# A change to a kernel

A Trainium2 kernel in Tile for eight cores. Each change is traced through the code before it is run; then its result is given, and at the end why.

## The inputs

From the reference program:

~~~python
kernel_name = 'mk_prb_d1_jaxref_r4_b132f3'
~~~

The reference program's inputs, by name, type and shape, before any split over the cores:

~~~text
L0_attn_x: bfloat16 [4, 2048, 256]
L0_attn_Wq: bfloat16 [256, 1024]
L0_attn_bq: bfloat16 [1024]
L0_attn_Wk: bfloat16 [256, 1024]
L0_attn_bk: bfloat16 [1024]
L0_attn_Wv: bfloat16 [256, 1024]
L0_attn_bv: bfloat16 [1024]
L0_attn_Wo: bfloat16 [1024, 256]
L0_attn_bo: bfloat16 [256]
L0_ffn_Wq: bfloat16 [256, 256]
L0_ffn_routers: bfloat16 [255, 256]
L0_ffn_leaf_keys: bfloat16 [256, 256]
L0_ffn_leaf_values: bfloat16 [256, 256]
L0_ffn_Wout_w: bfloat16 [256, 256]
L0_ffn_Wout_b: bfloat16 [256]
~~~

## The kernel

This version passes the check below.

~~~python
import concourse.bass as bass
import concourse.tile as tile
from concourse import mybir
from concourse.libnrt import get_dma_mask_from_physical, logical_to_physical_core_id
BF = mybir.dt.bfloat16
F32 = mybir.dt.float32
ACTF = mybir.ActivationFunctionType
ALU = mybir.AluOpType
EPS_LN = 1e-5
EPS_DEN = 1e-6
E1 = 2.718281828459045
NCH = 8
NARM = 128
GROUPS = [(0, 2), (2, 4), (4, 5), (5, 6), (6, 7), (7, 8)]
def input_shard_spec():
    return {"L0_attn_x": (("core_a", "core_b"), "hbm", None)}
def _peer(arm, rank):
    base = arm.logical - arm.logical % 8
    phys = logical_to_physical_core_id(base + rank, arm.node_id_4)
    return phys % 8, arm.pa.rid, get_dma_mask_from_physical(int(arm) % 128, phys)
def kernel(tc, ins, outs):
    nc = tc.nc
    x = ins["L0_attn_x"]
    out = outs[0]
    outv = out.rearrange("b (h c p) f -> (b h) p c f", h=2, c=NCH, p=128)
    row = lambda b: b.rearrange("(o n) -> o n", o=1)
    with (
        tc.sbuf_pool(name="sb", bufs=1) as sb,
        tc.sbuf_pool(name="wk", bufs=3) as wk,
        tc.manual_schedule(),
    ):
        X = sb.tile([128, NCH, 256], BF, name="X")
        xv = x.rearrange("b (c p) f -> p (b c) f", p=128)
        W = {n: sb.tile([128, 2, 1024], BF, name="W" + n) for n in "kvq"}
        R = {n: sb.tile([128, 1024], BF, name="R" + n) for n in "kv"}
        R["q"] = R["k"]
        brow = {n: sb.tile([1, 1024], BF, name="brow" + n) for n in "kv"}
        brow["q"] = brow["k"]
        Wo = sb.tile([128, 8, 256], BF, name="Wo")
        FWq = sb.tile([128, 2, 256], BF, name="FWq")
        RT_n = sb.tile([128, 2, 256], BF, name="RT_n")
        LV = sb.tile([128, 2, 256], BF, name="LV")
        WO2 = sb.tile([128, 2, 256], BF, name="WO2")
        b1 = sb.tile([128, 256], BF, name="b1")
        b2 = sb.tile([128, 256], BF, name="b2")
        ident = sb.tile([128, 128], BF, name="ident")
        mask = sb.tile([128, 2, 4, 128], BF, name="mask")
        neg1 = sb.tile([128, 1], F32, name="neg1")
        epsln = sb.tile([128, 1], F32, name="epsln")
        junk = sb.tile([128, 1], F32, name="junk")
        Rst = sb.tile([128, 8, 65], BF, name="Rst")
        XN = sb.tile([128, NCH, 256], BF, name="XN")
        Vx = sb.tile([128, NCH, 16, 65], BF, name="Vx")
        nc.sync.dma_start(out=X[:, 0:2, :], in_=xv[:, 0:2, :])
        nc.scalar.dma_start(out=X[:, 2:4, :], in_=xv[:, 2:4, :])
        nc.sync.dma_start(out=X[:, 4:6, :], in_=xv[:, 4:6, :])
        nc.scalar.dma_start(out=X[:, 6:8, :], in_=xv[:, 6:8, :])
        nc.vector.memset(neg1[:], -1.0)
        nc.vector.memset(epsln[:], EPS_LN / (E1 * E1))
        nc.vector.memset(XN[:, :, 0:1], 1.0)
        nc.vector.memset(RT_n[:, 1, :], 0.0)
        nc.scalar.activation(out=junk[:], in_=epsln[:], func=ACTF.Sqrt, bias=epsln[:])
        nc.gpsimd.memset(ident[:], 1.0)
        nc.gpsimd.affine_select(out=ident[:], in_=ident[:], pattern=[[1, 128]], compare_op=ALU.is_equal,
                                fill=0.0, base=0, channel_multiplier=-1)
        kv = lambda w: w.rearrange("(k p) n -> p k n", p=128)
        def load_w(n, eng):
            w, b = ins["L0_attn_W" + n], ins["L0_attn_b" + n]
            eng.dma_start(out=W[n][:], in_=kv(w))
            eng.dma_start(out=R[n][:], in_=w[0:1, :].to_broadcast([128, 1024]))
            eng.dma_start(out=brow[n][:], in_=row(b))
        wkd = ins["L0_attn_Wk"]
        for h in range(2):
            hs = slice(h * 512, (h + 1) * 512)
            nc.sync.dma_start(out=W["k"][:, :, hs], in_=kv(wkd)[:, :, hs])
            nc.sync.dma_start(out=R["k"][:, hs], in_=wkd[0:1, hs].to_broadcast([128, 512]))
            if h == 0:
                nc.sync.dma_start(out=brow["k"][:], in_=row(ins["L0_attn_bk"]))
        rt = ins["L0_ffn_routers"]
        nc.gpsimd.dma_start(out=RT_n[:, 0, :], in_=rt[0:128, :])
        nc.gpsimd.dma_start(out=RT_n[0:127, 1, :], in_=rt[128:255, :])
        nc.gpsimd.dma_start(out=LV[:], in_=kv(ins["L0_ffn_leaf_values"]))
        nc.gpsimd.dma_start(out=WO2[:], in_=kv(ins["L0_ffn_Wout_w"]))
        nc.gpsimd.dma_start(out=FWq[:], in_=kv(ins["L0_ffn_Wq"]))
        nc.gpsimd.memset(Rst[:], 0.0)
        nc.gpsimd.memset(Vx[:, :, :, 64:65], 1.0)
        load_w("v", nc.sync)
        nc.sync.dma_start(out=b1[:], in_=row(ins["L0_attn_bo"]).to_broadcast([128, 256]))
        nc.sync.dma_start(out=b2[:], in_=row(ins["L0_ffn_Wout_b"]).to_broadcast([128, 256]))
        nc.sync.dma_start(out=Wo[:], in_=ins["L0_attn_Wo"].rearrange("(t p) n -> p t n", p=128))
        land = [sb.tile([128, 8, b - a, 256], BF, name=f"land{g}") for g, (a, b) in enumerate(GROUPS)]
        with tc.collective(replica_groups=[list(range(8))],
                           shared_outs=[Rst[:]] + [l[:] for l in land], sems=1 + len(GROUPS)) as cc:
            p8_cm = tc.psum_pool(name="p8", bufs=1)
            p8 = p8_cm.__enter__()
            free = list(range(8))
            held = {}
            def bank(shape, dt, name, at=None, hold=False):
                if at is None:
                    at = free.pop(0)
                    if not hold:
                        free.append(at)
                t = p8.tile(shape, dt, name=name, tag=f"b{at}")
                if hold:
                    held[id(t)] = at
                return t
            xnT = sb.tile([128, 2, 1024], BF, name="xnT")
            st6 = sb.tile([128, NCH, 6], F32, name="st6")
            mv = sb.tile([128, NCH, 2], F32, name="mv")
            rs = sb.tile([128, NCH], F32, name="rs")
            def warm(n):
                pw = bank([128, 512], F32, "warm")
                for i in range(n):
                    nc.tensor.matmul(pw[:, 0:128], lhsT=ident[:], rhs=ident[:], start=True, stop=True)
            def ln_a(h):
                cr = range(4 * h, 4 * h + 4)
                for c in cr:
                    nc.vector.bn_stats(out=st6[:, c, :], in_=X[:, c, :])
                    if c % 4:
                        nc.vector.bn_aggr(out=mv[:, c - 1, :], in_=st6[:, c - 1, :])
                nc.vector.bn_aggr(out=mv[:, 4 * h + 3, :], in_=st6[:, 4 * h + 3, :])
                nc.scalar.activation(out=rs[:, 4 * h:4 * h + 4], in_=mv[:, 4 * h:4 * h + 4, 1], func=ACTF.Sqrt,
                                     bias=epsln[:], scale=1.0 / (E1 * E1))
            def ln_b(h):
                h0 = 4 * h
                nc.vector.reciprocal(rs[:, h0:h0 + 4], rs[:, h0:h0 + 4])
                for c in range(h0, h0 + 4):
                    nc.vector.tensor_scalar(out=XN[:, c, 1:256], in0=X[:, c, 1:256], scalar1=mv[:, c, 0:1],
                                            scalar2=rs[:, c:c + 1], op0=ALU.subtract, op1=ALU.mult)
            def ln_c(q):
                ptx = bank([128, 2, 2, 128], BF, "ptx")
                for ci in range(2):
                    for k in range(2):
                        nc.tensor.transpose(ptx[:, k, ci, :], XN[:, 2 * q + ci, k * 128:(k + 1) * 128], ident[:])
                dst = xnT[:, :, q * 256:(q + 1) * 256]
                src = ptx[:].rearrange("p k c t -> p k (c t)")
                if q >= 2:
                    nc.vector.tensor_copy(dst, src)
                else:
                    nc.scalar.copy(dst, src)
                if q == 1:
                    nc.scalar.activation(out=junk[:], in_=neg1[:], func=ACTF.Exp, bias=neg1[:])
            ff = {}
            G = sb.tile([128, 2, 256], BF, name="G")
            P = sb.tile([128, 2, 256], BF, name="P")
            def transpose_w(src):
                p = bank([128, 2, 2, 128], BF, "pw", hold=True)
                for k in range(2):
                    for m in range(2):
                        nc.tensor.transpose(p[:, k, m, :], src[:, m, k * 128:(k + 1) * 128], ident[:])
                return p
            def evac_w(p, name):
                d = sb.tile([128, 2, 256], BF, name=name)
                nc.scalar.copy(d[:], p[:].rearrange("p k m n -> p k (m n)"))
                free.append(held.pop(id(p)))
                return d
            def prep_w(n, eng, h0=0, h1=1024):
                w = h1 - h0
                eng.tensor_tensor(out=W[n][:, :, h0:h1], in0=W[n][:, :, h0:h1],
                                  in1=R[n][:, h0:h1].unsqueeze(1).to_broadcast([128, 2, w]), op=ALU.subtract)
                eng.tensor_scalar(
                    out=W[n][0:1, 0, h0:h1], in0=brow[n][:, h0:h1], scalar1=0.0 if n == "v" else 1.0, scalar2=E1,
                    op0=ALU.add, op1=ALU.mult)
            fq = sb.tile([128, 2, 256], BF, name="fq")
            f0 = sb.tile([128, 2], F32, name="f0")
            warm(36)
            wtr = [transpose_w(RT_n), transpose_w(LV)]
            warm(8)
            ln_a(0)
            ln_a(1)
            ln_b(0)
            ln_b(1)
            for q in range(4):
                ln_c(q)
                if q == 1:
                    wtr.append(transpose_w(WO2))
            prep_w("k", nc.gpsimd, 0, 256)
            prep_w("k", nc.gpsimd, 256, 512)
            prep_w("k", nc.gpsimd, 512, 1024)
            load_w("q", nc.sync)
            nc.vector.tensor_copy(f0[:], FWq[:, :, 0])
            for k in range(2):
                nc.vector.tensor_scalar(out=fq[:, k, :], in0=FWq[:, k, :], scalar1=f0[:, k:k + 1], scalar2=None,
                                        op0=ALU.subtract)
            prep_w("v", nc.gpsimd)
            prep_w("q", nc.gpsimd)
            bs = sb.tile([128, 256], F32, name="bs")
            nc.gpsimd.tensor_tensor(out=bs[:], in0=b1[:], in1=b2[:], op=ALU.add)
            nc.gpsimd.tensor_scalar_mul(bs[:], bs[:], 1.0 / 128)
            nc.gpsimd.memset(mask[:], 1.0)
            nc.gpsimd.affine_select(out=mask[:], in_=mask[:], pattern=[[0, 2], [0, 4], [1, 128]], compare_op=ALU.is_ge,
                                    fill=0.0, base=0, channel_multiplier=-1)
            cs = lambda c: slice(c * 128, (c + 1) * 128)
            KT = sb.tile([128, 8, 1024], BF, name="KT")
            QT = sb.tile([128, 8, 1024], BF, name="QT")
            def proj(w, dst, t):
                for half in range(2):
                    hs = slice(half * 512, (half + 1) * 512)
                    ps = bank([128, 512], F32, "psj")
                    for k in range(2):
                        nc.tensor.matmul(ps[:], lhsT=w[:, k, t * 128:(t + 1) * 128], rhs=xnT[:, k, hs],
                                         start=(k == 0), stop=(k == 1))
                    e = wk.tile([128, 512], BF, name="e")
                    nc.scalar.activation(out=e[:], in_=ps[:], func=ACTF.Exp, scale=1.0 / E1)
                    nc.vector.scalar_tensor_tensor(out=dst[:, t, hs], in0=e[:], scalar=E1, in1=ps[:],
                                                   op0=ALU.min, op1=ALU.max)
            def ffn_g2():
                pg = bank([128, 2, 256], F32, "pg")
                for cb in range(2):
                    for k in range(2):
                        nc.tensor.matmul(pg[:, cb, :], lhsT=fq[:, k, cb * 128:(cb + 1) * 128], rhs=ff["rtT"][:, k, :],
                                         start=(k == 0), stop=(k == 1))
                nc.vector.tensor_copy(G[:], pg[:])
            lvs = sb.tile([128, 2, 2, 128], BF, name="lvs")
            def ffn_p1():
                pair = ff["lvT"][:].rearrange("p k (n two) -> p k n two", two=2)
                nc.gpsimd.tensor_tensor(out=lvs[:, :, 0, :], in0=pair[:, :, :, 1], in1=pair[:, :, :, 0], op=ALU.add)
                nc.gpsimd.tensor_tensor(out=lvs[:, :, 1, :], in0=pair[:, :, :, 1], in1=pair[:, :, :, 0], op=ALU.subtract)
            def ffn_p2():
                pp = bank([128, 2, 256], F32, "pp")
                for mb in range(2):
                    for k in range(2):
                        nc.tensor.matmul(pp[:, mb, :], lhsT=lvs[:, k, mb, :], rhs=ff["woT"][:, k, :],
                                         start=(k == 0), stop=(k == 1))
                nc.vector.scalar_tensor_tensor(out=P[:, 0, :], in0=pp[:, 0, :], scalar=1.0 / 256, in1=bs[:],
                                               op0=ALU.mult, op1=ALU.add)
                nc.vector.tensor_scalar_mul(P[:, 1, :], pp[:, 1, :], 1.0 / 256)
            T = sb.tile([128, NCH, 128], F32, name="T")
            t7T = sb.tile([128, 1024], BF, name="t7T")
            def gates(h):
                pz = bank([128, 4, 128], F32, "pz")
                for ci in range(4):
                    c = 4 * h + ci
                    for k in range(2):
                        nc.tensor.matmul(pz[:, ci, 0:127], lhsT=xnT[:, k, cs(c)], rhs=G[:, k, 0:127],
                                         start=(k == 0), stop=(k == 1))
                nc.scalar.activation(out=T[:, 4 * h:4 * h + 4, 0:127], in_=pz[:, :, 0:127], func=ACTF.Tanh,
                                     scale=0.5 / E1)
            def gates7(h):
                hs = slice(h * 512, (h + 1) * 512)
                pz = bank([128, 512], F32, "pz7")
                for k in range(2):
                    nc.tensor.matmul(pz[:], lhsT=G[:, k, 127:255], rhs=xnT[:, k, hs], start=(k == 0), stop=(k == 1))
                nc.scalar.activation(out=t7T[:, hs], in_=pz[:], func=ACTF.Tanh, scale=0.5 / E1)
            lp = [sb.tile([128, NCH, 1 << l], BF, name=f"lp{l}") for l in range(8)]
            nc.gpsimd.memset(lp[0][:], 1.0)
            tm = sb.tile([128, NCH, 64], F32, name="tm")
            def tree(l):
                n = 1 << l
                nv = lp[l + 1][:].rearrange("p c (n two) -> p c n two", two=2)
                tl = T[:, :, n - 1:2 * n - 1]
                m = tm[:, :, 0:n]
                nc.gpsimd.tensor_tensor(out=m, in0=tl, in1=lp[l][:], op=ALU.mult)
                nc.gpsimd.tensor_tensor(out=nv[:, :, :, 1], in0=lp[l][:], in1=m, op=ALU.add)
                nc.gpsimd.tensor_tensor(out=nv[:, :, :, 0], in0=lp[l][:], in1=m, op=ALU.subtract)
            lpT = sb.tile([128, 2, 1024], BF, name="lpT")
            def lptr(h):
                hs = slice(h * 512, (h + 1) * 512)
                pl = bank([128, 4, 128], BF, "pl")
                for ci in range(4):
                    nc.tensor.transpose(pl[:, ci, :], lp[7][:, 4 * h + ci, :], ident[:])
                nc.scalar.copy(lpT[:, 0, hs], pl[:].rearrange("p c t -> p (c t)"))
                nc.gpsimd.tensor_tensor(out=lpT[:, 1, hs], in0=t7T[:, hs], in1=lpT[:, 0, hs], op=ALU.mult)
            Sb = sb.tile([128, NCH, 8, 65], BF, name="Sb")
            Sf = [sb.tile([128, 8, 65], F32, name=f"Sf{i}") for i in range(5)]
            KTOK = {}
            def ktr(c):
                ptk = bank([128, 8, 128], BF, "ptk")
                for t in range(8):
                    nc.tensor.transpose(ptk[:, t, :], KT[:, t, cs(c)], ident[:])
                kt = wk.tile([128, 8, 128], BF, name="kt")
                if c in (0, 7):
                    nc.vector.tensor_copy(kt[:], ptk[:])
                else:
                    nc.scalar.copy(kt[:], ptk[:])
                KTOK[c] = kt
            def vproj(c):
                for half in range(2):
                    ps = bank([128, 512], F32, "psv")
                    for k in range(2):
                        nc.tensor.matmul(ps[:], lhsT=xnT[:, k, cs(c)], rhs=W["v"][:, k, half * 512:(half + 1) * 512],
                                         start=(k == 0), stop=(k == 1))
                    vsrc, vdst = ps[:].rearrange("p (h e) -> p h e", e=64), Vx[:, c, 8 * half:8 * half + 8, 0:64]
                    if c in (2, 4, 6):
                        nc.vector.tensor_scalar_mul(vdst, vsrc, 1.0 / E1)
                    else:
                        nc.scalar.mul(vdst, vsrc, 1.0 / E1)
            def state(c):
                kt = KTOK.pop(c)
                for a in range(2):
                    asl = slice(4 * a, 4 * a + 4)
                    ps = bank([128, 4, 65], F32, "pst")
                    for p in range(4):
                        t = 4 * a + p
                        for par in range(2):
                            nc.tensor.matmul(ps[par * 64:(par + 1) * 64, p, :],
                                             lhsT=kt[:, t, par * 64:(par + 1) * 64],
                                             rhs=Vx[:, c, 2 * t + par, :], start=True, stop=True)
                    cur = Sf[c % 5][:, asl] if c < NCH - 1 else Sb[:, c, asl]
                    if c == 0:
                        nc.vector.tensor_copy(cur, ps[:])
                    else:
                        nc.vector.tensor_tensor(out=cur, in0=ps[:], in1=Sf[(c - 1) % 5][:, asl], op=ALU.add)
                if c < NCH - 2:
                    nc.gpsimd.tensor_copy(Sb[:, c, :, :], Sf[c % 5][:])
            def kp(t):
                proj(W["k"], KT, t)
                if t < 3:
                    n_ = ("rtT", "lvT", "woT")[t]
                    ff[n_] = evac_w(wtr[t], n_)
                if t == 4:
                    ffn_g2()
            def tr(*ls):
                for l in ls:
                    tree(l)
            def st2(c):
                state(c)
                state(c + 1)
            def gt(h):
                gates(h)
                gates7(h)
            Q = lambda t: proj(W["q"], QT, t)
            for t in range(7):
                kp(t)
            V, T_ = vproj, ktr
            SP = sb.tile([128, NCH, 8, 65], BF, name="SP")
            def mk_sp(c):
                if c:
                    (nc.vector if c < 3 else nc.gpsimd).tensor_tensor(out=SP[:, c], in0=Sb[:, c - 1], in1=Rst[:], op=ALU.add)
            UL = [(0, 0), (1, 0), (0, 1), (1, 1)] + [(c, g) for c in range(2, NCH) for g in range(2)]
            F = sb.tile([128, NCH, 256], BF, name="F")
            AM, ON, OT, PF = {}, {}, {}, {}
            def scores(u):
                c, g = UL[u]
                pa = [bank([128, 4, 128], F32, "pa", 2 * (u % 2) + i) for i in range(2)]
                for p in range(4):
                    t = 4 * g + p
                    for par in range(2):
                        rows = slice(par * 64, par * 64 + 64)
                        nc.tensor.matmul(pa[par][:, p, :], lhsT=KT[rows, t, cs(c)], rhs=QT[rows, t, cs(c)],
                                         start=True, stop=True)
                am = wk.tile([128, 2, 4, 128], BF, name="am", bufs=4)
                dv = u == 1 or (3 < u < 14 and u % 2 == 0)
                if dv:
                    nc.vector.tensor_tensor(out=am[:, 0], in0=pa[0][:], in1=mask[:, 0], op=ALU.mult)
                for par in range(1 if dv else 0, 2):
                    nc.scalar.copy(am[:, par], pa[par][:])
                    nc.gpsimd.affine_select(out=am[:, par], in_=am[:, par], pattern=[[0, 4], [1, 128]],
                                            compare_op=ALU.is_ge, fill=0.0, base=0, channel_multiplier=-1)
                AM[u] = am
            V(0); kp(7); V(1); V(2); T_(0); gt(0); Q(0); gt(1); ffn_p1(); tr(0, 1, 2, 3, 4, 5, 6); Q(1)
            T_(1); Q(2); st2(0); ffn_p2(); Q(3); T_(2); V(3); Q(4); T_(3); V(4); st2(2); T_(4); V(5); T_(5); Q(5); lptr(0); st2(4); Q(6); lptr(1)
            V(6); T_(6); V(7); T_(7); scores(0); free[:] = [2, 3, 4, 5, 6, 7]; st2(6)
            for arm in tc.SwitchCoreId([mybir.EngineType.Pool], n=NARM):
                r = arm.logical % 8
                if r % 2 == 0:
                    pid, rid, m = _peer(arm, r + 1)
                    cc.remote_dma(Rst[:], Sb[:, NCH - 1, :, :], remote_sem=cc.sems[0], pid=pid,
                                  routing_id=rid, dma_engine_mask=m)
                else:
                    src = logical_to_physical_core_id(arm.logical - 1, arm.node_id_4)
                    m = get_dma_mask_from_physical(src, int(arm) % 128)
                    cc.wait_inc(cc.sems[0], bin(m).count("1"), acquire=[Rst[:]])
            def inter(u, v=None):
                c, g = UL[u]
                first = v is None
                if first:
                    v = [bank([128, 4, 65], F32, "pn", 4 + 2 * (u % 2) + i) for i in range(2)]
                for p in range(4):
                    t = 4 * g + p
                    for par in range(2):
                        rows = slice(par * 64, par * 64 + 64)
                        nc.tensor.matmul(v[par][:, p, :], lhsT=QT[rows, t, cs(c)],
                                         rhs=(SP[rows, c, t, :] if c else Rst[rows, t, :]),
                                         start=first and p == 0, stop=not first and p == 3)
                return v
            def intra(u, v=None):
                c, g = UL[u]
                am = AM.pop(u)
                first = v is None
                if first:
                    v = [bank([128, 4, 65], F32, "pn", 4 + 2 * (u % 2) + i) for i in range(2)]
                for par in range(2):
                    for p in range(4):
                        t = 4 * g + p
                        nc.tensor.matmul(v[par][:, p, :], lhsT=am[:, par, p, :], rhs=Vx[:, c, 2 * t + par, :],
                                         start=first and p == 0, stop=not first and p == 3)
                return v
            def den(u, v, i=0, rden=None):
                c, g = UL[u]
                if rden is None:
                    rden = wk.tile([128, 2, 2, 4], F32, name="rden")
                if g == 0:
                    ON[c] = wk.tile([128, 16, 64], BF, name="On")
                for par in range(2):
                    nc.vector.tensor_scalar_add(rden[:, i, par], v[par][:, :, 64], EPS_DEN * E1 * E1)
                return rden
            def norm(us, vs, rden=None):
                n = len(us)
                if rden is None:
                    rden = den(us[0], vs[0])
                nc.vector.reciprocal(rden[:, 0:n], rden[:, 0:n])
                for i, (u, v) in enumerate(zip(us, vs)):
                    c, g = UL[u]
                    onv = ON[c][:, 8 * g:8 * g + 8, :].rearrange("p (b a) e -> p a b e", a=2)
                    for par in range(2):
                        nc.vector.tensor_tensor(out=onv[:, par], in0=v[par][:, :, 0:64],
                                                in1=rden[:, i, par].unsqueeze(2).to_broadcast([128, 4, 64]), op=ALU.mult)
            def otr(u):
                c, g = UL[u]
                po = bank([128, 4, 128], BF, "po", 1 + u % 2)
                Of = ON[c][:].rearrange("p (t a) e -> p t (a e)", a=2)
                for p in range(4):
                    nc.tensor.transpose(po[:, p, :], Of[:, 4 * g + p, :], ident[:])
                ot = wk.tile([128, 4, 128], BF, name="ot", bufs=5)
                if u % 2 == 0 or u == 2 * NCH - 1:
                    nc.vector.tensor_copy(ot[:], po[:])
                else:
                    nc.scalar.copy(ot[:], po[:])
                OT[(c, g)] = ot
            def outproj(c, last=False):
                pf = bank([128, 256], F32, "pf", {0: 1, NCH - 1: 0}.get(c, 3))
                for k in range(2):
                    nc.tensor.matmul(pf[:], lhsT=lpT[:, k, cs(c)], rhs=P[:, k, :], start=(k == 0), stop=False)
                for g in range(2):
                    if last and g == 0:
                        otr(NU - 1)
                    ot = OT.pop((c, g))
                    for p in range(4):
                        nc.tensor.matmul(pf[:], lhsT=ot[:, p, :], rhs=Wo[:, 4 * g + p, :], start=False,
                                         stop=(g == 1 and p == 3))
                nc.vector.tensor_tensor(out=F[:, c, :], in0=pf[:], in1=X[:, c, :], op=ALU.add)
                send(c)
            def send(c):
                for g, (a, b) in enumerate(GROUPS):
                    if b != c + 1:
                        continue
                    for arm in tc.SwitchCoreId([mybir.EngineType.Pool, mybir.EngineType.SP], n=NARM):
                        r = arm.logical % 8
                        if r:
                            pid, rid, m = _peer(arm, 0)
                            cc.remote_dma(land[g][:, r, :, :], F[:, a:b, :], remote_sem=cc.sems[1 + g],
                                          pid=pid, routing_id=rid, dma_engine_mask=m)
                        else:
                            tot = 0
                            for s in range(1, 8):
                                sp = logical_to_physical_core_id(arm.logical + s, arm.node_id_4)
                                tot += bin(get_dma_mask_from_physical(sp, int(arm) % 128)).count("1")
                            nc.sync.dma_start(out=outv[0, :, a:b, :], in_=F[:, a:b, :])
                            cc.wait_inc(cc.sems[1 + g], tot, acquire=[land[g][:]])
                            for d in range(a, b):
                                nc.sync.dma_start(out=outv[1:8, :, d, :].rearrange("s p f -> p s f"),
                                                  in_=land[g][:, 1:8, d - a, :])
            nc.gpsimd.tensor_copy(Sb[:, NCH - 2, :, :], Sf[(NCH - 2) % 5][:])
            Q(7)
            NU = 2 * NCH
            scores(1)
            mk_sp(1)
            v0 = intra(0)
            scores(2)
            inter(0, v0)
            norm([0], [v0])
            v1 = intra(1)
            inter(1, v1)
            norm([1], [v1])
            scores(3)
            mk_sp(2)
            otr(0)
            va = inter(2)
            intra(2, va)
            norm([2], [va])
            scores(4)
            otr(1)
            vb = inter(3)
            scores(5)
            intra(3, vb)
            norm([3], [vb])
            for k in range(2, NCH):
                ua, ub = 2 * k, 2 * k + 1
                if ub + 1 < NU:
                    scores(ub + 1)
                va = inter(ua)
                vb = inter(ub)
                if k + 1 < NCH:
                    mk_sp(k + 1)
                if ub + 2 < NU:
                    scores(ub + 2)
                otr(ua - 2)
                intra(ua, va)
                if k == NCH - 1:
                    norm([ua], [va])
                    intra(ub, vb)
                    norm([ub], [vb])
                else:
                    rd = den(ua, va)
                    intra(ub, vb)
                    den(ub, vb, 1, rd)
                    norm([ua, ub], [va, vb], rd)
                otr(ub - 2)
                if k == 2:
                    outproj(0)
                outproj(k - 1)
            otr(NU - 2)
            outproj(NCH - 1, last=True)
            p8_cm.__exit__(None, None, None)
~~~

## The check

Each version is built for the chip and then run in the instruction-level simulator with its race detector on. The run must end, and the outputs must be finite and agree with the reference within bounds. A version can fail by a data race, a semaphore race, a deadlock, NaN or inf, wrong values, a read of memory that it has not written, or a refusal by the build. The simulator fills memory that was never written with NaN and refuses most reads of bytes that still belong to an earlier tile. Tile gives a tile its slot at its first write; tiles of one tag take their slots in the order in which the code first writes them, while other ready work may be reordered; a deadlock over slots is found when the kernel is built.

## Change 1, to the kernel above

~~~diff
--- before.py
+++ after.py
@@ -269,7 +269,7 @@
                 for t in range(8):
                     nc.tensor.transpose(ptk[:, t, :], KT[:, t, cs(c)], ident[:])
                 kt = wk.tile([128, 8, 128], BF, name="kt")
-                if c in (0, 7):
+                if c in (0, 2, 4, 5, 6, 7):
                     nc.vector.tensor_copy(kt[:], ptk[:])
                 else:
                     nc.scalar.copy(kt[:], ptk[:])
@@ -281,10 +281,7 @@
                         nc.tensor.matmul(ps[:], lhsT=xnT[:, k, cs(c)], rhs=W["v"][:, k, half * 512:(half + 1) * 512],
                                          start=(k == 0), stop=(k == 1))
                     vsrc, vdst = ps[:].rearrange("p (h e) -> p h e", e=64), Vx[:, c, 8 * half:8 * half + 8, 0:64]
-                    if c in (2, 4, 6):
-                        nc.vector.tensor_scalar_mul(vdst, vsrc, 1.0 / E1)
-                    else:
-                        nc.scalar.mul(vdst, vsrc, 1.0 / E1)
+                    nc.scalar.mul(vdst, vsrc, 1.0 / E1)
             def state(c):
                 kt = KTOK.pop(c)
                 for a in range(2):
@@ -331,6 +328,8 @@
             F = sb.tile([128, NCH, 256], BF, name="F")
             AM, ON, OT, PF = {}, {}, {}, {}
             def scores(u):
+                maskit(u, scores_mm(u))
+            def scores_mm(u):
                 c, g = UL[u]
                 pa = [bank([128, 4, 128], F32, "pa", 2 * (u % 2) + i) for i in range(2)]
                 for p in range(4):
@@ -339,18 +338,20 @@
                         rows = slice(par * 64, par * 64 + 64)
                         nc.tensor.matmul(pa[par][:, p, :], lhsT=KT[rows, t, cs(c)], rhs=QT[rows, t, cs(c)],
                                          start=True, stop=True)
+                return pa
+            def maskit(u, pa):
                 am = wk.tile([128, 2, 4, 128], BF, name="am", bufs=4)
                 dv = u == 1 or (3 < u < 14 and u % 2 == 0)
                 if dv:
                     nc.vector.tensor_tensor(out=am[:, 0], in0=pa[0][:], in1=mask[:, 0], op=ALU.mult)
-                for par in range(1 if dv else 0, 2):
+                for par in (1,) if dv else (1, 0):
                     nc.scalar.copy(am[:, par], pa[par][:])
                     nc.gpsimd.affine_select(out=am[:, par], in_=am[:, par], pattern=[[0, 4], [1, 128]],
                                             compare_op=ALU.is_ge, fill=0.0, base=0, channel_multiplier=-1)
                 AM[u] = am
             V(0); kp(7); V(1); V(2); T_(0); gt(0); Q(0); gt(1); ffn_p1(); tr(0, 1, 2, 3, 4, 5, 6); Q(1)
             T_(1); Q(2); st2(0); ffn_p2(); Q(3); T_(2); V(3); Q(4); T_(3); V(4); st2(2); T_(4); V(5); T_(5); Q(5); lptr(0); st2(4); Q(6); lptr(1)
-            V(6); T_(6); V(7); T_(7); scores(0); free[:] = [2, 3, 4, 5, 6, 7]; st2(6)
+            V(6); T_(6); V(7); T_(7); scores(0); pa1 = scores_mm(1); free[:] = [4, 5, 6, 7]; st2(6); maskit(1, pa1)
             for arm in tc.SwitchCoreId([mybir.EngineType.Pool], n=NARM):
                 r = arm.logical % 8
                 if r % 2 == 0:
@@ -365,7 +366,7 @@
                 c, g = UL[u]
                 first = v is None
                 if first:
-                    v = [bank([128, 4, 65], F32, "pn", 4 + 2 * (u % 2) + i) for i in range(2)]
+                    v = [bank([128, 4, 65], F32, "pn", 4 + 2 * ((u + 1) % 2) + i) for i in range(2)]
                 for p in range(4):
                     t = 4 * g + p
                     for par in range(2):
@@ -379,7 +380,7 @@
                 am = AM.pop(u)
                 first = v is None
                 if first:
-                    v = [bank([128, 4, 65], F32, "pn", 4 + 2 * (u % 2) + i) for i in range(2)]
+                    v = [bank([128, 4, 65], F32, "pn", 4 + 2 * ((u + 1) % 2) + i) for i in range(2)]
                 for par in range(2):
                     for p in range(4):
                         t = 4 * g + p
@@ -404,11 +405,16 @@
                     c, g = UL[u]
                     onv = ON[c][:, 8 * g:8 * g + 8, :].rearrange("p (b a) e -> p a b e", a=2)
                     for par in range(2):
-                        nc.vector.tensor_tensor(out=onv[:, par], in0=v[par][:, :, 0:64],
-                                                in1=rden[:, i, par].unsqueeze(2).to_broadcast([128, 4, 64]), op=ALU.mult)
+                        def tt(i=i, par=par, v=v, onv=onv):
+                            nc.vector.tensor_tensor(out=onv[:, par], in0=v[par][:, :, 0:64],
+                                                    in1=rden[:, i, par].unsqueeze(2).to_broadcast([128, 4, 64]),
+                                                    op=ALU.mult)
+                        if i == 1 and par == 1:
+                            return tt
+                        tt()
             def otr(u):
                 c, g = UL[u]
-                po = bank([128, 4, 128], BF, "po", 1 + u % 2)
+                po = bank([128, 4, 128], BF, "po", 1 - u % 2)
                 Of = ON[c][:].rearrange("p (t a) e -> p t (a e)", a=2)
                 for p in range(4):
                     nc.tensor.transpose(po[:, p, :], Of[:, 4 * g + p, :], ident[:])
@@ -454,14 +460,13 @@
             nc.gpsimd.tensor_copy(Sb[:, NCH - 2, :, :], Sf[(NCH - 2) % 5][:])
             Q(7)
             NU = 2 * NCH
-            scores(1)
             mk_sp(1)
             v0 = intra(0)
-            scores(2)
+            v1 = intra(1)
             inter(0, v0)
             norm([0], [v0])
-            v1 = intra(1)
             inter(1, v1)
+            scores(2)
             norm([1], [v1])
             scores(3)
             mk_sp(2)
@@ -480,26 +485,29 @@
                 if ub + 1 < NU:
                     scores(ub + 1)
                 va = inter(ua)
+                if ub + 2 < NU:
+                    scores(ub + 2)
                 vb = inter(ub)
                 if k + 1 < NCH:
                     mk_sp(k + 1)
-                if ub + 2 < NU:
-                    scores(ub + 2)
+                intra(ua, va)
                 otr(ua - 2)
-                intra(ua, va)
                 if k == NCH - 1:
                     norm([ua], [va])
                     intra(ub, vb)
                     norm([ub], [vb])
+                    fin = None
                 else:
                     rd = den(ua, va)
                     intra(ub, vb)
                     den(ub, vb, 1, rd)
-                    norm([ua, ub], [va, vb], rd)
+                    fin = norm([ua, ub], [va, vb], rd)
                 otr(ub - 2)
                 if k == 2:
                     outproj(0)
                 outproj(k - 1)
+                if fin:
+                    fin()
             otr(NU - 2)
             outproj(NCH - 1, last=True)
             p8_cm.__exit__(None, None, None)
~~~

### Trace

1. Hunks in order.
   - `ktr`: the copy of `ptk` to `kt` goes to the vector engine for c in 0, 2, 4, 5, 6, 7.
   - `vproj`: the scaled evacuation into `Vx` is always on the scalar engine.
   - `scores`: split into `scores_mm(u)` (PE, banks 2*(u%2)+i) and `maskit(u, pa)` (tag `am`, bufs=4); the non-`dv` order becomes par 1, then 0.
   - Prologue: `pa1 = scores_mm(1)` precedes `st2(6)`, `free[:] = [4, 5, 6, 7]`, and `maskit(1, pa1)` follows.
   - `inter`/`intra`: banks 4+2*((u+1)%2)+i, so even u takes 6,7 and odd u takes 4,5.
   - `norm`: the last multiply (i=1, par=1) is returned as a closure.
   - `otr`: the bank is `1 - u % 2` instead of `1 + u % 2`.
   - Opening of the tail: `intra(1)` moves up, `scores(1)` is removed, `scores(2)` moves down.
   - Main loop: `scores(ub + 2)` precedes `inter(ub)`, `otr(ua - 2)` follows `intra(ua, va)`, and `fin()` runs after `outproj(k - 1)`.

2. Engine moves. Are the operands legal? `nc.vector.tensor_copy(kt[:], ptk[:])` has one PSUM input and an SBUF output, and `nc.scalar.mul(vdst, vsrc, 1.0 / E1)` reads PSUM into SBUF. The Trainium skill's PSUM page lets both engines read PSUM. Values and shapes are unchanged, and Tile draws the dependencies. This closes.

3. Prologue banks. `scores(0)` takes 0,1 and `scores_mm(1)` takes 2,3. `pa1` stays live across `st2(6)`; could `st2(6)` claim 2 or 3? state(6) pops 4,5 and state(7) pops 6,7, since `free` holds only those. `maskit(1, pa1)` then reads banks 2,3. Unit 1 is (c=1, g=0), needing KT and QT t=0..3; `Q(3)` and `kp(3)` are earlier. For u=1, `dv` holds: the vector engine reads `mask`, built by gpsimd long before, and the loop `(1,)` fills am[:, 1]. Both halves are written. `Q(7)` then pops 4 and 5, whose state(6) tiles are consumed by vector instructions written earlier. This closes.

4. Start of the tail. `intra(0)` takes 6,7, previously state(7), whose readers come earlier. `intra(1)` takes 4,5, previously `Q(7)`'s `psj`, also read earlier. Each opens with `start=first and p == 0`. By the PSUM page that clears the bits of the bank over the quadrants, and p=1..3 then overwrite disjoint columns. `inter(0, v0)` and `inter(1, v1)` continue with start False and accumulate. The two groups interleave but lie in different banks, so neither clears the other's bits. `inter(1)` reads SP[:, 1], written by `mk_sp(1)` before it. AM[0] and AM[1] exist from the prologue. This closes.

5. Does `norm` with one unit lose a multiply? With n=1, i is only 0, so `i == 1 and par == 1` never holds and both `tt()` calls run. With two units it returns at the very last multiply; the default arguments bind v, i, par and onv. In the loop the result is stored in `fin` and called.

6. `fin` at k=2: it reads vb[1] of u=5 (bank 5) and `rd`, and writes ON[2]'s g=1 half. Readers of ON[2] are otr(4) and otr(5) at k=3. The next user of bank 5 is inter(7) at k=3, written after `fin()`. outproj(0) and outproj(1), which run before `fin`, use OT of chunks 0 and 1 only. ON has three slots: ON[3] reuses ON[0], last read by otr(2) at k=2. No cycle here.

7. `am` slots: at k=2, scores(7) needs the slot of am 3, released by `intra(3, vb)` earlier. At k=3, scores(8) needs am 4, read by intra(4) at k=2, and scores(9) needs am 5, read by intra(5). This closes.

8. `otr` banks before the loop: otr(0) takes bank 1, whose scores(2) tile `maskit(2)` has read. scores(4) takes 0,1. otr(1) takes bank 0 after scores(4)'s pa[0], read by its vector multiply. Every reader precedes the new tile's writer in the code.

9. First trip, k=2: scores(6) in 0,1; inter(4) in 6,7; scores(7) in 2,3; inter(5) in 4,5. otr(2) follows scores(6)'s pa[1] in bank 1, and otr(3) follows pa[0] in bank 0. outproj(0) has pf in bank 1 after otr(2), whose `ot` copy is earlier; outproj(1) uses bank 3 after scores(7)'s pa[1]. Each outproj finishes its own pf, with the `F` add, before another tile asks for that tag. This closes.

10. Last trip, k=7: ub=15, so no scores. inter(14) in 6,7, inter(15) in 4,5, otr(12) in bank 1, otr(13) in bank 0, outproj(6) in bank 3. `fin = None`, and both norms are single, so nothing is dropped.

11. The end: `otr(NU - 2)` is otr(14), bank 1. Then `outproj(NCH - 1, last=True)`: the pf bank is `{0: 1, NCH - 1: 0}.get(c, 3)`, so c=7 gives bank 0, tag `b0`. The two matmuls `nc.tensor.matmul(pf[:], lhsT=lpT[:, k, cs(c)], ...)` write pf first, so pf holds the only slot of `b0` (`bufs=1`).

12. Inside that function, at g=0, `if last and g == 0: otr(NU - 1)` runs otr(15). Its bank is 1 - 15 % 2 = 0, again tag `b0`. Does pf end before that? No: pf still awaits four matmuls for g=0, four for g=1 (the last with stop), and the read `in0=pf[:]` into F. All are written after otr(15). The g=1 matmuls take `OT.pop((7, 1))`, which is exactly otr(15)'s `ot`.

13. Could the scheduler run pf's remaining work first? The g=1 matmuls read `ot`, copied from `po`, and `po` is written by transposes that need the `b0` slot. That slot is freed only after pf's last accessor. So po waits for pf's release, and pf's release waits for po's copy: a cycle no reordering breaks. The old formula gave otr(15) bank 1 + 1 = 2, apart from pf in bank 0, so the remap of `otr` without the `NCH - 1: 0` entry creates it.

14. Weighing: no race, unwritten read or illegal operand appeared in the other hunks. The cycle over `b0` is certain on every schedule and independent of data and of the core. A deadlock over slots is found when the kernel is built, so this comes before anything is simulated. The forecast is a deadlock at otr(15) within the last outproj.

Verdict before the run: it deadlocks (chance of passing: 2 in 100).

### Result

The version deadlocked.

~~~text
concourse.bass_interp.DeadlockException: Deadlock detected!
Tile po_2709 (needed by I-2710, InstMatmult from kernel.py::420) is waiting for a slot of tag 'b0' of pool 'p8' (bufs=1); all of that tag's slots are held by pf_2706.
If the tiles on a line above must be live at the same time, raise bufs= for their tag or give some of them another tag.
Core 0, ins I-2711, InstMatmult from kernel.py::420 deadlocked waiting for instruction I-2710, InstMatmult from kernel.py::420 to start in instruction I-2711
Core 0, ins I-2712, InstMatmult from kernel.py::420 deadlocked waiting for instruction I-2710, InstMatmult from kernel.py::420 to start in instruction I-2712
Core 0, ins I-2715, InstTensorCopy from kernel.py::423 deadlocked waiting for instruction I-2710, InstMatmult from kernel.py::420 to complete in instruction I-2715
Core 0, ins I-2715, InstTensorCopy from kernel.py::423 deadlocked waiting for instruction I-2711, InstMatmult from kernel.py::420 to complete in instruction I-2715
Core 0, ins I-2715, InstTensorCopy from kernel.py::423 deadlocked waiting for instruction I-2712, InstMatmult 
~~~

## Trying a fix

Steps 11 to 13 found this fault: po_2709, needed by I-2710, is otr(15)'s tile, and pf_2706, holding b0, is chunk 7's. The last pf needs a bank otr(15) leaves alone; bank 2 is free once scores(15) is read, and otr's remap stays.

~~~diff
--- before.py
+++ after.py
@@ -426,5 +426,5 @@
                 OT[(c, g)] = ot
             def outproj(c, last=False):
-                pf = bank([128, 256], F32, "pf", {0: 1, NCH - 1: 0}.get(c, 3))
+                pf = bank([128, 256], F32, "pf", {0: 1, NCH - 1: 2}.get(c, 3))
                 for k in range(2):
                     nc.tensor.matmul(pf[:], lhsT=lpT[:, k, cs(c)], rhs=P[:, k, :], start=(k == 0), stop=False)
~~~

The last pf holds b2 while otr(15) takes b0, last used by otr(13), whose copy comes earlier. The last tile of b2 before pf is scores(15)'s pa[0], read by a scalar copy at k=6, so no cycle forms. Chunks 0 to 6 keep their banks. Remaining risk is a fault elsewhere that the refused build hid; the banks, the ON and am slots and fin recount cleanly, so a pass is likely. Chance of passing: 93 in 100.

The patched version passed the check.

The pass confirms that nothing behind the refused build fails the check; the patched version was not run on a chip. The patch cures the fault and gives up no part of the change, since `otr` keeps `1 - u % 2`. Deleting the `NCH - 1: 0` entry would also part the tiles: the default bank 3 last held the finished `pf` of chunk 6. No hunk was tested alone.

## Why change 1 failed

The rule is the slot rule that the message prints: a tile waits while all slots of its tag are held, and a slot is freed only after its tile's last accessor. With `bufs=1`, a tile that is first written while the slot is held, and whose result the holder's last accessor needs, can never get that slot; as the message puts it, raise `bufs=` for the tag or give one of the two tiles another tag. Before the change `1 + u % 2` gave u=15 bank 2, clear of the entry `NCH - 1: 0`.

On a chip. The build stops while the instructions are being ordered, so no program exists and nothing reaches a chip.

The trace in hindsight. The deciding steps are 11 to 13, and they hold; the result bears out the pair and the tag that they named, and step 14's claim that the build finds it. Recounted, otr(14) is in bank 1, and units 14 and 15 are in banks 6,7 and 4,5. The doubts closed in steps 3 to 10, on the prologue banks, the `am` slots and the delayed `fin`, were open until a build went through; the patched version keeps those lines and passes. Nothing rested on left-out lines.

To carry over. When a change remaps the fixed PSUM banks of one helper, recompute the tag of every call, special cases such as a `last` branch included, and check it against each tile still open at that point in a pool with `bufs=1`.
